# A change to a kernel

A Trainium2 kernel in Tile. Each change is traced through the code before it is run; then its result is given, and at the end why.

## The inputs

From the reference program:

~~~python
kernel_name = 'mk_xattn_ffn_d4_seqx_r4_1cd042'
~~~

The reference program's inputs, by name, type and shape:

~~~text
x: float32 [2, 512, 256]
ctx_1024: float32 [2, 1024, 256]
L0_xattn_cos: float32 [1024, 32]
L0_xattn_sin: float32 [1024, 32]
L0_xattn_ln_lat_g: float32 [256]
L0_xattn_ln_lat_b: float32 [256]
L0_xattn_ln_ctx_g: float32 [256]
L0_xattn_ln_ctx_b: float32 [256]
L0_xattn_Wq: float32 [256, 1024]
L0_xattn_Wkv: float32 [256, 2048]
L0_xattn_Wo: float32 [1024, 256]
L0_xattn_bo: float32 [256]
L0_ffn_w1: float32 [1024, 256]
L0_ffn_conv_w: float32 [1024, 1, 3]
L0_ffn_conv_b: float32 [1024]
L0_ffn_w2: float32 [256, 1024]
L1_xattn_Wq: float32 [256, 256]
L1_xattn_bq: float32 [256]
L1_xattn_Wk: float32 [256, 256]
L1_xattn_bk: float32 [256]
L1_xattn_Wv: float32 [256, 256]
L1_xattn_bv: float32 [256]
L1_xattn_Wo: float32 [256, 256]
L1_xattn_bo: float32 [256]
L1_ffn_w1: float32 [8, 704, 256]
L1_ffn_w2: float32 [8, 256, 704]
L1_ffn_w3: float32 [8, 704, 256]
L1_ffn_new_w1: float32 [1, 704, 256]
L1_ffn_new_w2: float32 [1, 256, 704]
L1_ffn_new_w3: float32 [1, 704, 256]
L1_ffn_gate_weight: float32 [8, 256]
L1_ffn_new_gate_weight: float32 [1, 256]
L1_ffn_gate_bias: float32 [1]
L2_xattn_Wq: float32 [256, 256]
L2_xattn_Wk: float32 [256, 256]
L2_xattn_Wv: float32 [256, 256]
L2_xattn_gru_wih: float32 [768, 256]
L2_xattn_gru_whh: float32 [768, 256]
L2_xattn_gru_bih: float32 [768]
L2_xattn_gru_bhh: float32 [768]
L2_xattn_slot_norm_w: float32 [256]
L2_xattn_input_norm_w: float32 [256]
L2_ffn_Wq: float32 [256, 256]
L2_ffn_bq: float32 [256]
L2_ffn_Wk: float32 [256, 256]
L2_ffn_bk: float32 [256]
L2_ffn_Wv: float32 [256, 256]
L2_ffn_bv: float32 [256]
L2_ffn_Wo: float32 [256, 256]
L2_ffn_bo: float32 [256]
L2_ffn_gW: float32 [256, 8]
L2_ffn_gb: float32 [8]
L2_ffn_W1: float32 [8, 256, 512]
L2_ffn_b1: float32 [8, 512]
L2_ffn_W2: float32 [8, 512, 256]
L2_ffn_b2: float32 [8, 256]
L2_ffn_ln1_g: float32 [256]
L2_ffn_ln1_b: float32 [256]
L2_ffn_ln2_g: float32 [256]
L2_ffn_ln2_b: float32 [256]
L3_xattn_Wq: float32 [256, 256]
L3_xattn_bq: float32 [256]
L3_xattn_Wk: float32 [256, 256]
L3_xattn_bk: float32 [256]
L3_xattn_Wv: float32 [256, 256]
L3_xattn_bv: float32 [256]
L3_ffn_router_weight: float32 [16, 256]
L3_ffn_e_bias: float32 [16]
L3_ffn_gate_w: float32 [16, 128, 256]
L3_ffn_up_w: float32 [16, 128, 256]
L3_ffn_down_w: float32 [16, 256, 128]
L3_ffn_sh_gate_w: float32 [256, 256]
L3_ffn_sh_up_w: float32 [256, 256]
L3_ffn_sh_down_w: float32 [256, 256]
~~~

## The kernel

This version passes the check below. Parts that the changes do not touch are left out, as marked.

~~~python
import math
from contextlib import ExitStack
import concourse.bass as bass
import concourse.tile as tile
from concourse import mybir
from concourse.masks import make_identity
from concourse._compat import with_exitstack
F32 = mybir.dt.float32
F32R = mybir.dt.float32r
BF16 = mybir.dt.bfloat16
I32 = mybir.dt.int32
AF = mybir.ActivationFunctionType
ALU = mybir.AluOpType
AX = mybir.AxisListType
PSUM = bass.MemoryType.PSUM
P = 128
B = 2
N = 512
S = 1024
D = 256
NT = N // P
ST = S // P
MAGIC = 12582912.0
LIMIT = 2e-5
def run(g):
    for _ in g:
        pass
def chain(*gs):
    for g in gs:
        yield from g
def merge(*parts):
    order = []
    for j, (g, n, t0, t1) in enumerate(parts):
        order += [(t0 + (t1 - t0) * (k + 0.5) / n, j) for k in range(n)]
    for _, j in sorted(order):
        next(parts[j][0], None)
        yield
    for p in parts:
        yield from p[0]
def weave(main, side, n=1):
    for _ in main:
        for _ in range(n):
            next(side, None)
    run(side)
class Part:
    def __init__(self, net, es, name):
        self.net, self.nc, self.name = net, net.nc, name
        self.pool = lambda n, bufs=1, **kw: es.enter_context(net.tc.tile_pool(name=name + n, bufs=bufs, reuse_waits="tile", **kw))
        self.wp, self.wk, self.db, self.small = self.pool("w"), self.pool("wk"), self.pool("db", 2), self.pool("sm", 3)
    def ps(self, shape=(P, 512)):
        return self.net.t(self.psA, list(shape), F32, "psA")
    def ps2(self, shape=(P, 1024)):
        return self.net.t(self.psS, list(shape), F32, "psS")
    def parts(self, n, tag):
        return [self.net.t(self.wk, [P, 2, n], F32R, self.name + tag + e) for e in "hl"]
    def to_T(self, y, hi, lo):
        pt = self.ps2((P, 2, 512))
        for c in range(2):
            for t in range(4):
                self.nc.tensor.transpose(pt[:, c, t * P : (t + 1) * P], y[:, t, c * P : (c + 1) * P], self.net.ident)
        self.net.split_into(hi, lo, pt, self.nc.scalar, self.nc.vector)
class Routed(Part):
    def __init__(self, net, es, name, experts, width):
        super().__init__(net, es, name)
        nc = net.nc
        self.experts, self.tiles = experts, (2 * B * N + experts * (P - 1)) // P
        self.width = width
        self.ws = self.pool("ws", 3)
        self.psA, self.psS = self.pool("pa", 2, space=PSUM), self.pool("ps", 3, space=PSUM)
        dram = es.enter_context(net.tc.tile_pool(name=name + "dram", bufs=1, space=bass.MemoryType.DRAM))
        self.rows = dram.tile([B * N, D], F32, tag=name + "rows", name=name + "rows")
        self.outs = dram.tile([self.tiles * P, D], F32, tag=name + "outs", name=name + "outs")
    def table(self, b, y):
        self.nc.sync.dma_start(self.rows[b * N : b * N + N].rearrange("(t p) d -> p t d", p=P), y)
    def assign(self, v):
        net, nc, name = self.net, self.nc, self.name
        T = B * NT
        new = lambda shape, tag, dt=F32: net.t(self.wk, shape, dt, name + tag)
        top, ti, tf = new([P, T, 8], "top"), new([P, T, 8], "ti", mybir.dt.uint32), new([P, T, 8], "tf")
        for t in range(T):
            nc.vector.max(top[:, t, :], v[:, t, :])
            nc.vector.max_index(ti[:, t, :], top[:, t, :], v[:, t, :])
        nc.vector.tensor_copy(tf, ti)
        one = [new([P, T, 16], f"one{k}") for k in range(2)]
        for k in range(2):
            nc.vector.tensor_tensor(one[k], net.iota[:, None, 0:16].to_broadcast([P, T, 16]), tf[:, :, k : k + 1].to_broadcast([P, T, 16]), ALU.is_equal)
        mask, before = new([P, T, 16], "mask"), new([P, T + 1, 16], "before")
# ... lines 88 to 110 left out
        slot = new([P, T, 2], "slot")
# ... lines 112 to 114 left out
        self.slot = new([P, T, 2], "slotu", mybir.dt.uint32)
# ... lines 116 to 130 left out
        E = self.experts - 1
# ... lines 132 to 138 left out
        nc.vector.tensor_copy(self.eid, ef)
        return top
    def run(self, packed, hidden, chunks):
        net, nc, name = self.net, self.nc, self.name
        for i in range(self.tiles):
            x = net.t(self.db, [P, D], F32, name + "x", bufs=3)
            nc.gpsimd.indirect_dma_start(out=x, out_offset=None, in_=self.rows, in_offset=bass.IndirectOffsetOnAxis(ap=self.inv[:, i : i + 1], axis=0))
            e = nc.values_load(
                self.eid[0:1, i : i + 1], engines=[mybir.EngineType.SP], min_val=0, max_val=self.experts - 1,
                skip_runtime_bounds_check_because="a count of experts but one",
            )
            w = net.t(self.ws, [P, self.width], F32, name + "ew")
            nc.sync.dma_start(w, packed[bass.ds(e, 1)].rearrange("o p c -> p (o c)"))
            pt = self.ps((P, 2, P))
            for c in range(2):
                nc.tensor.transpose(pt[:, c, :], x[:, c * P : (c + 1) * P], net.ident)
            xT = net.t(self.db, [P, 2, P], F32, name + "xT")
            nc.scalar.copy(xT, pt)
            h = hidden(w, xT)
            po = self.ps((P, D))
            w2 = w[:, self.width - chunks * D :].rearrange("p (c d) -> p c d", d=D)
            for c in range(chunks):
                nc.tensor.matmul(po, h[:, c, :], w2[:, c, :], start=c == 0, stop=c == chunks - 1)
            o = net.t(self.db, [P, D], F32, name + "oo")
            nc.scalar.copy(o, po)
            nc.scalar.dma_start(self.outs[i * P : (i + 1) * P], o)
    def combine(self, b, acc, cw):
        net, nc = self.net, self.nc
        for t in range(NT):
            for k in range(2):
                u = b * NT + t
                y = net.t(self.db, [P, D], F32, self.name + "y2", bufs=4)
                nc.gpsimd.indirect_dma_start(
                    out=y, out_offset=None, in_=self.outs, in_offset=bass.IndirectOffsetOnAxis(ap=self.slot[:, u, k : k + 1], axis=0)
                )
                nc.vector.scalar_tensor_tensor(acc[:, t, :], y, cw[:, u, k : k + 1], acc[:, t, :], ALU.mult, ALU.add)
class Heads(Part):
    def __init__(self, net, es, name, nk, sets):
# ... lines 177 to 181 left out
        wp = self.wp
        names = ("Wq", "Wk", "Wv", "Wo") if name != "l3" else ("Wq", "Wk", "Wv")
        self.w = {n: net.loadw(wp, stage, f"{name}_{n}", D, D, name + n) for n in names}
        self.bq, self.bk = (net.load(wp, f"{name}_{n}", [P, 2], name + n) for n in ("bq", "bk"))
        self.bv = net.load(wp, name + "_bv", [P, D], name + "bv")
        self.ks = [wp.tile([P, 2, nk], F32R, tag=f"{name}ks{i}", name=f"{name}ks{i}") for i in range(sets)]
        self.qs = [wp.tile([P, 2, 2, N], F32R, tag=f"{name}qs{i}", name=f"{name}qs{i}") for i in range(sets)]
# ... lines 189 to 194 left out
        self.augs = [wp.tile([P, NT, P], F32, tag=f"{name}aug{i}", name=f"{name}aug{i}") for i in range(2)]
        for t in self.augs:
            nc.vector.memset(t, 0.0)
        self.of = {}
    def ps1(self, shape=(P, 512)):
        return self.net.t(self.psM, list(shape), F32, "psM")
    def ctx_T(self, b):
        net, nc = self.net, self.nc
        c = self.parts(S, "c")
        for half in range(2):
            cx = net.t(self.wk, [P, 4, D], F32, self.name + "cx")
            nc.sync.dma_start(cx, net.i["ctx"][b, half * 512 : half * 512 + 512].rearrange("(t p) d -> p t d", p=P))
            cols = slice(half * 512, half * 512 + 512)
            self.to_T(cx, c[0][:, :, cols], c[1][:, :, cols])
            yield
        return c
    def queries_T(self, b):
        net = self.net
        y = net.t(self.wk, [P, NT, D], F32, self.name + "cx")
        net.layernorm(self.small, net.x[b], NT, y)
        yield
        c = [p[:, :, 0:N] for p in self.parts(S, "c")]
        self.to_T(y, *c)
        yield
        return c
    def kv(self, b, c):
        net, nc, nk = self.net, self.nc, self.nk
        kh, kl = self.parts(nk, "k")
        for m in range(2):
            net.proj(self.ps2((P, nk)), kh[:, m, :], kl[:, m, :], self.w["Wk"], m, self.bk, *c)
            yield
        v = net.t(self.wk, [P, nk // P, 16, 32], F32, self.name + "v", bufs=2)
        nc.gpsimd.memset(v[:, :, :, 16:32], 1.0)
        wv = self.w["Wv"]
        for t0 in range(0, nk // P, 4):
            pv = self.ps2((P, 4, D))
            for t in range(4):
                tt = slice((t0 + t) * P, (t0 + t + 1) * P)
                net.mm3(pv[:, t, :], [(c[0][:, k, tt], c[1][:, k, tt], wv[0][:, k, :], wv[1][:, k, :]) for k in range(2)])
            heads = lambda a: a.rearrange("p t (h f) -> p t h f", f=16)
            nc.vector.tensor_tensor(
                v[:, t0 : t0 + 4, :, 0:16], heads(pv), heads(self.bv[:, None, :].to_broadcast([P, 4, D])), ALU.add
            )
            yield
        self.of[b] = [kh, kl, v]
    def q(self, b, c):
        net = self.net
        qh, ql = self.parts(N, "q")
        for m in range(2):
            net.proj(self.ps2((P, N)), qh[:, m, :], ql[:, m, :], self.w["Wq"], m, self.bq, *c)
            yield
        self.of[b] += [qh, ql]
    def stack(self, u):
# ... lines 248 to 251 left out
        for j in range(2):
            nc.vector.memset(q[64 * j + 32 : 64 * j + 34, :, j, :].bitcast(F32), 0.0)
            for dst, parts in ((q[:, :, j, :], (qh, ql, None, qh)), (k, (kh, kh, None, kl))):
                for r, src in enumerate(parts):
                    if src is not None:
                        row, out = quad * 32 + j * 16, 64 * j + 16 * r
                        nc.sync.dma_start(dst[out : out + 16].bitcast(F32), src[row : row + 16].bitcast(F32))
        return q, k, v
    def scores(self, s, q, k, pp, t, j, n0, n1):
        for n in range(n0, n1, 512):
            self.nc.tensor.matmul(s[:, n - n0 : n - n0 + 512], q[:, pp, j, t * P : t * P + P], k[:, pp, n : n + 512], start=True, stop=True)
        return s
    def shift(self, q, pp, v, parts):
        nc = self.nc
# ... lines 266 to 269 left out
        by = lambda a: a.rearrange("p (t j) -> p t j", j=2)
# ... lines 271 to 314 left out
    def exps(self, p, pp, scores):
        s = self.ps2((P, 2, 512))
        for j in range(2):
            scores(s[:, j, :], j)
        self.nc.scalar.activation(p, s, AF.Exp, scale=0.25)
    def softmax(self, put, between=lambda u: []):
        kt = self.nk // P
        ops = {0: self.stack(0)}
        for u in range(-1, 8):
            parts = []
            if u >= 0:
                parts.append((self.attend(u, *ops[u], self.exps, put), kt + 1, 0, 1))
            if u < 7:
                parts.append((self.tops(u + 1, *ops[u + 1][0:2]), 18, 0, 1))
            yield from merge(*parts, *between(u))
            if u < 6:
                ops[u + 2] = self.stack(u + 2)
class Net:
    def __init__(self, tc, ins, out, only=None):
        self.tc = tc
        self.nc = tc.nc
        self.i = ins
        self.out = out
        self.only = only
        self.uid = 0
    def t(self, pool, shape, dt, tag, bufs=None):
        self.uid += 1
        kw = {} if bufs is None else {"bufs": bufs}
        return pool.tile(shape, dt, tag=tag, name=f"{tag}_{self.uid}", **kw)
    def ps(self, shape=(P, 512), dt=F32):
        return self.t(self.psA, list(shape), dt, "psA")
    def ps2(self, shape=(P, 1024), dt=F32):
        return self.t(self.psS, list(shape), dt, "psS")
    def load(self, pool, name, shape, tag, eng=None, src=None, bufs=None):
        w = self.t(pool, shape, F32, tag, bufs)
        (eng or self.nc.sync).dma_start(w, self.i[name] if src is None else src)
        return w
    def split(self, pool, src, shape, tag, bufs=None, hi_eng=None, lo_eng=None):
        hi = self.t(pool, shape, F32R, tag + "h", bufs)
        lo = self.t(pool, shape, F32R, tag + "l", bufs)
        self.split_into(hi, lo, src, hi_eng, lo_eng)
        return hi, lo
    def split_into(self, hi, lo, src, hi_eng=None, lo_eng=None):
        nc = self.nc
        he = hi_eng or nc.vector
        if he is nc.scalar:
            nc.scalar.copy(hi, src)
        else:
            he.tensor_copy(hi, src)
        (lo_eng or nc.vector).tensor_tensor(lo, src, hi.bitcast(F32), ALU.subtract)
    def loadw(self, pool, stage, name, rows, cols, tag, src=None):
        c = rows // P
        s = (self.i[name] if src is None else src).rearrange("(c p) n -> p c n", p=P)
        hi = self.t(pool, [P, c, cols], F32R, tag + "h")
        lo = self.t(pool, [P, c, cols], F32R, tag + "l")
        n = min(cols, 1024 // c)
        for n0 in range(0, cols, n):
            w = self.t(stage, [P, c, n], F32, "wstage")
            m = min(n, cols - n0)
            self.nc.sync.dma_start(w[:, :, 0:m], s[:, :, n0 : n0 + m])
            self.split_into(hi[:, :, n0 : n0 + m], lo[:, :, n0 : n0 + m], w[:, :, 0:m], self.nc.gpsimd, self.nc.gpsimd)
        return hi, lo
    def mm3(self, out, pairs, first=True, last=True):
        n = len(pairs)
        for j, (ah, al, bh, bl) in enumerate(pairs):
            terms = [(ah, bh), (ah, bl), (al, bh)]
            for k, (a, b) in enumerate(terms):
                self.nc.tensor.matmul(out, a, b, start=first and j == 0 and k == 0, stop=last and j == n - 1 and k == 2)
    def hi_over_lo(self, pool, out, src):
        nc = self.nc
        at = self.t(pool, [P, 512], F32R, "hol")
        nc.scalar.activation(at, src, AF.Copy, scale=self.neglo)
        nc.vector.tensor_tensor(out, src, at.bitcast(F32), ALU.add)
    def rsqrt(self, pool, v, n):
# ... lines 389 to 391 left out
        for it in range(4):
# ... lines 393 to 398 left out
            y = z
        return y
    def stats(self, pool, x, nt):
        nc = self.nc
        mv = self.t(pool, [P, nt, 2], F32, "ln_mv")
        for t in range(nt):
            st = self.t(pool, [P, 6], F32, "ln_st")
            nc.vector.bn_stats(st, x[:, t, :])
            nc.vector.bn_aggr(mv[:, t, :], st)
        return mv
    def layernorm(self, pool, x, nt, out, eps=1e-5):
        nc = self.nc
        mv = self.stats(pool, x, nt)
        v = self.t(pool, [P, nt], F32, "ln_v")
        nc.vector.tensor_scalar_add(v, mv[:, :, 1], eps)
        r = self.rsqrt(pool, v, nt)
        for t in range(nt):
            nc.vector.tensor_scalar(out[:, t, :], x[:, t, :], mv[:, t, 0:1], r[:, t : t + 1], ALU.subtract, ALU.mult)
    def rmsnorm(self, pool, x, nt, out, eps):
        nc = self.nc
        mv = self.stats(pool, x, nt)
        v = self.t(pool, [P, nt], F32, "ln_v")
        nc.vector.tensor_tensor(v, mv[:, :, 0], mv[:, :, 0], ALU.mult)
        nc.vector.tensor_tensor(v, v, mv[:, :, 1], ALU.add)
        nc.vector.tensor_scalar_add(v, v, eps)
        r = self.rsqrt(pool, v, nt)
        for t in range(nt):
            nc.vector.tensor_scalar_mul(out[:, t, :], x[:, t, :], r[:, t : t + 1])
    def to_T(self, y, nt, hi, lo, pool=None, g=None, b=None, full=None):
        nc = self.nc
        for c in range(2):
            for t0 in range(0, nt, 4):
                pt = self.ps()
                for t in range(4):
                    nc.tensor.transpose(pt[:, t * P : (t + 1) * P], y[:, t0 + t, c * P : (c + 1) * P], self.ident)
                cols = slice(t0 * P, t0 * P + 512)
                if full is not None:
                    nc.vector.tensor_copy(full[:, c, cols], pt)
                if g is None:
                    nc.scalar.copy(hi[:, c, cols], pt)
                    nc.vector.tensor_tensor(lo[:, c, cols], pt, hi[:, c, cols].bitcast(F32), ALU.subtract)
                else:
                    f = self.t(pool, [P, 512], F32, "toT_f")
                    if b is None:
                        nc.scalar.activation(f, pt, AF.Identity, scale=g[:, c : c + 1])
                    else:
                        nc.scalar.activation(f, pt, AF.Identity, scale=g[:, c : c + 1], bias=b[:, c : c + 1])
                    self.split_into(hi[:, c, cols], lo[:, c, cols], f, lo_eng=nc.gpsimd)
    def run(self):
        tc, nc = self.tc, self.nc
        with ExitStack() as es:
            self.const = es.enter_context(tc.tile_pool(name="const", bufs=1))
            self.small = es.enter_context(tc.tile_pool(name="small", bufs=3, reuse_waits="tile"))
            self.ident = self.const.tile([P, P], F32, tag="ident", name="ident")
            make_identity(nc, self.ident)
            self.identb = self.const.tile([P, P], BF16, tag="identb", name="identb")
            nc.vector.tensor_copy(self.identb, self.ident)
            self.ones = self.const.tile([P, P], F32, tag="ones", name="ones")
            nc.vector.memset(self.ones, 1.0)
            ioi = self.const.tile([P, P], I32, tag="ioi", name="ioi")
            self.iota = self.const.tile([P, P], F32, tag="iota", name="iota")
            nc.gpsimd.iota(ioi, [[1, P]], channel_multiplier=0)
            nc.vector.tensor_copy(self.iota, ioi)
            toi = self.const.tile([P, B * NT], I32, tag="toi", name="toi")
            self.token = self.const.tile([P, B * NT], F32, tag="token", name="token")
            nc.gpsimd.iota(toi, [[P, B * NT]], channel_multiplier=1)
            nc.vector.tensor_copy(self.token, toi)
            self.upper = self.const.tile([P, P], F32, tag="upper", name="upper")
            nc.vector.tensor_scalar(self.upper, self.iota, self.token[:, 0:1], None, ALU.is_gt)
            self.x = []
            for b in range(B):
                x = self.const.tile([P, NT, D], F32, tag=f"x{b}", name=f"x{b}")
                nc.sync.dma_start(x, self.i["x"][b].rearrange("(t p) d -> p t d", p=P))
                self.x.append(x)
            for j, f in enumerate(("l0x", "l0f", "l1x", "l1f", "l2x", "l2f", "l3x", "l3f")):
                if self.only is None or j in self.only:
                    with ExitStack() as el:
                        pool = lambda name, bufs, **kw: el.enter_context(tc.tile_pool(name=f"{f}_{name}", bufs=bufs, reuse_waits="tile", **kw))
                        if f in ("l0x", "l0f", "l3f"):
                            self.small = pool("small", 3)
                            self.psA = pool("psA", 4, space=PSUM)
                            self.psS = pool("psS", 2, space=PSUM)
                        getattr(self, f)()
            for b in range(B):
                nc.sync.dma_start(self.out[b].rearrange("(t p) d -> p t d", p=P), self.x[b])
    def l0x(self):
        tc, nc = self.tc, self.nc
        with ExitStack() as es:
            wp = es.enter_context(tc.tile_pool(name="l0w", bufs=1, reuse_waits="tile"))
            db = es.enter_context(tc.tile_pool(name="l0db", bufs=2, reuse_waits="tile"))
            small = self.small
            gl, bl, gc, bc = (self.load(wp, n, [P, 2], n) for n in ("l0_lat_g", "l0_lat_b", "l0_ctx_g", "l0_ctx_b"))
            cos = self.load(wp, None, [P, ST, 32], "cos", src=self.i["l0_cos"].rearrange("(t p) f -> p t f", p=P))
            sin = self.load(wp, None, [P, ST, 32], "sin", src=self.i["l0_sin"].rearrange("(t p) f -> p t f", p=P))
            onecol = wp.tile([P, 16, 32], F32, tag="onecol", name="onecol")
            nc.vector.memset(onecol, 0.0)
            for h in range(16):
                nc.vector.memset(onecol[:, h, h : h + 1], 1.0)
            g32 = wp.tile([P, 32], F32, tag="g32", name="g32")
            nc.vector.tensor_reduce(g32, self.ident.rearrange("p (g h) -> p h g", g=4), AX.X, ALU.add)
            bsel = wp.tile([16, 16, 64], F32, tag="bsel", name="bsel")
# ... lines 500 to 502 left out
            def head(b):
# ... lines 504 to 513 left out
                for half in range(2):
                    cx = self.t(db, [P, 4, D], F32, "l0y")
                    nc.sync.dma_start(cx, self.i["ctx"][b, half * 512 : half * 512 + 512].rearrange("(t p) d -> p t d", p=P))
                    self.layernorm(small, cx, 4, cx)
                    yield
                    self.to_T(cx, 4, ch[:, :, half * 512 : half * 512 + 512], cl[:, :, half * 512 : half * 512 + 512], db, gc, bc)
                    yield
                st[b] = (lh, ll, ch, cl)
            def prep(b, pair, o):
# ... lines 523 to 528 left out
                wkv = [a[:, 256:768].rearrange("p (c n) -> p c n", c=2) for a in (wh, wl)]
                o["v"] = vv = self.t(db, [P, ST, P], F32, "l0v")
                o["k"] = ks = self.t(db, [P, 2, S], F32R, "l0ks")
                o["q"] = qs = self.t(db, [P, 2, N], F32R, "l0qs")
# ... lines 533 to 574 left out
            def attn(b, pair, o):
# ... lines 576 to 579 left out
                pend = []
                for kc in range(ST):
                    sc = self.ps2()
                    kcs = slice(kc * P, kc * P + P)
# ... lines 584 to 591 left out
                    for j in range(2):
                        nc.tensor.matmul(pav[64 * j : 64 * j + 64, :], o["v"][:, kc, 64 * j : 64 * j + 64], pr[:, j, :], start=kc == 0, stop=kc == ST - 1)
                    pend.append(pr)
                    if kc % 2 == 1:
                        for g in range(4):
                            nc.tensor.matmul(
                                sums[32 * g : 32 * g + 32, :], onecol[:, pair * 2 + g % 2, :], pend[g // 2][:, g % 2, :],
                                start=pair == 0 and kc == 1, stop=pair == 7 and kc == ST - 1,
                            )
                        pend = []
                    yield
                nc.scalar.copy(avs[:, pair, :], pav)
            def tail(b):
# ... lines 605 to 626 left out
                for t in range(NT):
                    nc.vector.tensor_tensor(self.x[b][:, t, :], self.x[b][:, t, :], po[t // 2][:, t % 2, 0:D], ALU.add)
            run(head(0))
            nxt = {}
            run(prep(0, 0, nxt))
            for u in range(16):
                b, pair = divmod(u, 8)
                cur, nxt = nxt, {}
                side = []
                if pair == 7 and b == 0:
                    side = [head(1), prep(1, 0, nxt)]
                elif u < 15:
                    side = [prep(b, pair + 1, nxt)]
                weave(attn(b, pair, cur), chain(*side))
                if pair == 7:
                    run(tail(b))
    def wquant(self, wp, stage, name, rows, cols, tag):
        nc = self.nc
# ... lines 645 to 658 left out
        nc.vector.tensor_scalar(q, junk, 1.0, None, ALU.min)
        return q, m
    def l0f(self):
        tc, nc = self.tc, self.nc
        small = self.small
        with ExitStack() as es:
            wp = es.enter_context(tc.tile_pool(name="f0w", bufs=1, reuse_waits="tile"))
            stage = es.enter_context(tc.tile_pool(name="f0s", bufs=2, reuse_waits="tile"))
            wk = es.enter_context(tc.tile_pool(name="f0wk", bufs=1, reuse_waits="tile"))
            db = es.enter_context(tc.tile_pool(name="f0db", bufs=2, reuse_waits="tile"))
# ... lines 669 to 741 left out
    def l1x(self):
        tc, nc = self.tc, self.nc
        with ExitStack() as es:
            H = Heads(self, es, "l1", S, 3)
# ... lines 746 to 748 left out
            rinv = wp.tile([P, 2, 8], F32, tag="l1rinv", name="l1rinv")
# ... lines 750 to 752 left out
            err = wp.tile([P, 8], F32, tag="l1err", name="l1err")
            def prep(b):
                c = yield from H.ctx_T(b)
                yield from H.kv(b, c)
                c = yield from H.queries_T(b)
                yield from H.q(b, c)
            T = 2 * NT
            def start(q, k, pp, o):
# ... lines 761 to 806 left out
            def refine(q, k, pp, o):
# ... lines 808 to 810 left out
                for e in range(3):
                    for g in range(2):
                        G = slice(g * NT, g * NT + NT)
# ... lines 814 to 821 left out
                        if e == 0:
                            nc.vector.scalar_tensor_tensor(d, sm, -4.0, rn[:, G], ALU.add, ALU.mult)
                        else:
                            a, c = (self.t(small, [P, NT], F32, f"l1e{x}{g}") for x in "ac")
                            nc.vector.tensor_tensor(a, dv[g], dv[g], ALU.mult)
# ... lines 827 to 838 left out
            def relus(p, pp, scores):
                if pp == 0:
                    s = ps2((P, 2, 512))
                    for j in range(2):
                        scores(s[:, j, :], j)
                    nc.scalar.activation(p, s, AF.Relu)
                else:
                    for j in range(2):
                        s = H.ps1()
                        scores(s, j)
                        nc.vector.tensor_scalar_max(p[:, j, :], s, 0.0)
            def put(u, o):
                b, quad = divmod(u, 4)
                nc.vector.tensor_scalar_mul(
                    ots[b][:, :, quad * 64 : quad * 64 + 64].rearrange("p t (g f) -> p t g f", g=4), o[:, :, :, 0:16], 0.25
                )
                e = self.t(small, [P, NT, 4], F32, "l1e")
                nc.vector.tensor_scalar(e, o[:, :, :, 16], 0.25, -1.0, ALU.mult, ALU.add)
                nc.vector.tensor_reduce(err[:, u : u + 1], e, AX.XY, ALU.max, apply_absolute_value=True)
            ots = [self.t(wk, [P, NT, D], F32, f"l1o{b}") for b in range(B)]
            run(prep(0))
            ops, os = {}, {}
            def begin(u):
                ops[u], os[u] = H.stack(u), {}
                yield
                for pp in range(2):
                    yield from start(*ops[u][0:2], pp, os[u])
            def middle(u):
                for pp in range(2):
                    yield from refine(*ops[u][0:2], pp, os[u])
            for u in range(-2, 8):
                parts = []
# ... lines 871 to 876 left out
                if u == 1:
                    parts.append((prep(1), 10, 0, 1))
                run(merge(*parts))
            pt = ps()
            far = self.t(small, [P, 1], F32, "l1far")
# ... lines 882 to 912 left out
            with tc.If(rv > 0):
                for b in range(B):
                    run(prep(b))
                    for quad in range(4):
                        u = b * 4 + quad
                        ops = H.stack(u)
                        for pp in range(2):
                            newton(*ops[0:2], pp)
                        run(H.attend(u, *ops, relus, put))
            for b in range(B):
                oh, ol = (p[:, :, 0:N] for p in H.parts(S, "c"))
# ... lines 924 to 930 left out
    def proj(self, ps, oh, ol, w, m, bias, xh, xl):
        nc = self.nc
        mm = slice(m * P, m * P + P)
        n = oh.shape[-1]
        for n0 in range(0, n, 512):
            cols = slice(n0, n0 + 512)
            self.mm3(ps[:, cols], [(w[0][:, c, mm], w[1][:, c, mm], xh[:, c, cols], xl[:, c, cols]) for c in range(2)])
        if bias is None:
            self.split_into(oh, ol, ps, nc.scalar, nc.vector)
        else:
            nc.scalar.activation(oh, ps, AF.Identity, bias=bias[:, m : m + 1])
            nc.vector.scalar_tensor_tensor(ol, ps, bias[:, m : m + 1], oh.bitcast(F32), ALU.add, ALU.subtract)
    def out_proj(self, b, w, oh, ol, bias):
        nc = self.nc
        if bias is not None:
            nc.gpsimd.tensor_tensor(self.x[b], self.x[b], bias[:, None, :].to_broadcast([P, NT, D]), ALU.add)
        for t in range(NT):
            tt = slice(t * P, t * P + P)
            po = self.ps((P, D))
            self.mm3(po, [(oh[:, c, tt], ol[:, c, tt], w[0][:, c, :], w[1][:, c, :]) for c in range(2)])
            nc.vector.tensor_tensor(self.x[b][:, t, :], self.x[b][:, t, :], po, ALU.add)
    def sparse_tau(self, small, db, q, k, pair):
        nc = self.nc
        T = 2 * NT
# ... lines 955 to 978 left out
        for it in range(3):
# ... lines 980 to 991 left out
            tau = self.newton(small, tau, sm, n, T)
        return mx, tau
    def logits(self, part, out, x, w, bias=None):
        nc = self.nc
        nt, E = out.shape[1:]
        pl = part.ps((P, nt, E))
        for t in range(nt):
            tt = slice(t * P, t * P + P)
            self.mm3(pl[:, t, :], [(x[0][:, c, tt], x[1][:, c, tt], w[0][:, c, :], w[1][:, c, :]) for c in range(2)])
        if bias is None:
            nc.vector.tensor_copy(out, pl)
        else:
            nc.vector.tensor_tensor(out, pl, bias[:, None, :].to_broadcast([P, nt, E]), ALU.add)
    def sigmoid_small(self, pool, x, shape, tag):
        nc = self.nc
        o = self.t(pool, shape, F32, tag)
        nc.scalar.activation(o, x, AF.Tanh, scale=0.5)
        nc.vector.tensor_scalar(o, o, 0.5, 0.5, ALU.mult, ALU.add)
        return o
    def topk_mask(self, pool, v, E, k, tag):
        nc = self.nc
# ... lines 1013 to 1022 left out
        for j in range(k):
            o = mask if j == 0 else one
            nc.vector.tensor_tensor(o, io, f8[:, :, j : j + 1].to_broadcast([P, NT, E]), ALU.is_equal)
            if j:
                nc.vector.tensor_tensor(mask, mask, one, ALU.add)
        return mask
    def rowsum(self, pool, v, tag):
        o = self.t(pool, [P, NT], F32, tag)
        self.nc.vector.tensor_reduce(o, v, AX.X, ALU.add)
        return o
    def l1f(self):
        nc = self.nc
        EP, HC, T = 16, 6, B * NT
        with ExitStack() as es:
            R = Routed(self, es, "f1", 9, 2 * 2 * HC * P + HC * D)
# ... lines 1038 to 1057 left out
            def hidden(w, x):
                h = self.t(R.db, [P, HC, P], F32, "f1h")
                w4 = w[:, 0 : 4 * HC * P].rearrange("p (g k n) -> p g k n", g=2, k=2)
                for c0 in (0, 3):
# ... lines 1062 to 1065 left out
                            for k in range(2):
                                nc.tensor.matmul(s[:, g, c, :], w4[:, g, k, cols], x[:, k, :], start=k == 0, stop=k == 1)
                    th = self.t(R.db, [P, 3, P], F32, "f1th")
                    nc.scalar.activation(th, s[:, 0, 0:3, :], AF.Tanh, scale=0.5)
                    nc.vector.scalar_tensor_tensor(th, th, 1.0, s[:, 0, 0:3, :], ALU.add, ALU.mult)
                    nc.vector.tensor_tensor(h[:, c0 : c0 + 3, :], th, s[:, 1, 0:3, :], ALU.mult)
                return h
            R.run(self.i["f1_w"], hidden, HC)
            for b in range(B):
                R.combine(b, self.x[b], cw)
    def glu(self, db, hh, hl, pg, pu, m):
        nc = self.nc
        th = self.t(db, [P, 512], F32, "glu_t")[0:m]
        nc.scalar.activation(th, pg, AF.Tanh, scale=0.5)
        nc.vector.scalar_tensor_tensor(th, th, 1.0, pg, ALU.add, ALU.mult)
        nc.vector.tensor_tensor(th, th, pu, ALU.mult)
        self.split_into(hh, hl, th, nc.scalar, nc.gpsimd)
    def moe_out(self, b, parts, cw, acc):
        nc = self.nc
        for t in range(NT):
            tt = slice(t * P, t * P + P)
            po = self.ps((P, D))
            self.mm3(po, [(hh[:, tt], hl[:, tt], wh, wl) for hh, hl, wh, wl in parts])
            nc.vector.scalar_tensor_tensor(acc[:, t, :], po, cw[:, t], acc[:, t, :], ALU.mult, ALU.add)
    def l2x(self):
        nc = self.nc
        with ExitStack() as es:
            Q = Part(self, es, "l2")
            wp, wk, db, small = Q.wp, Q.wk, Q.db, Q.small
            Q.psA, psU = Q.pool("pa", 4, space=PSUM), Q.pool("pu", 4, space=PSUM)
            ps = Q.ps
            wq, wkk, wv = (self.loadw(wp, wk, f"l2_W{n}", D, D, f"l2w{n}") for n in "qkv")
            wih = self.loadw(wp, wk, "l2_wih", D, 768, "l2wih")
            whh = self.loadw(wp, wk, "l2_whh", D, 768, "l2whh")
            bih = self.load(wp, "l2_bih", [P, 768], "l2bih")
            bhh = self.load(wp, "l2_bhh", [P, 768], "l2bhh")
            sw = self.load(wp, "l2_sw", [P, 2], "l2sw")
            iw = self.load(wp, "l2_iw", [P, 2], "l2iw")
            nc.gpsimd.tensor_tensor(bih[:, 0:512], bih[:, 0:512], bhh[:, 0:512], ALU.add)
            new = lambda pool, n, tag, dt=F32R: [self.t(pool, [P, 2, n], dt, tag + e) for e in "hl"]
            st = {}
            def to_T(y, out, g=None):
                for c in range(2):
                    pt = ps()
                    for t in range(NT):
                        nc.tensor.transpose(pt[:, t * P : t * P + P], y[:, t, c * P : c * P + P], self.ident)
                    if g is None:
                        self.split_into(out[0][:, c, :], out[1][:, c, :], pt, nc.scalar, nc.vector)
                    else:
                        f = self.t(db, [P, 512], F32, "l2f")
                        nc.scalar.activation(f, pt, AF.Copy, scale=g[:, c : c + 1])
                        self.split_into(out[0][:, c, :], out[1][:, c, :], f, nc.vector, nc.gpsimd)
            def kv(b):
                kk, vv = new(wk, S, f"l2k{b}"), [self.t(wk, [P, ST, D], F32R, f"l2v{b}{e}") for e in "hl"]
                for half in range(2):
                    cx = self.t(wk, [P, 4, D], F32, "l2cx")
                    nc.sync.dma_start(cx, self.i["ctx"][b, half * 512 : half * 512 + 512].rearrange("(t p) d -> p t d", p=P))
                    self.rmsnorm(small, cx, 4, cx, 1e-6)
                    yield
                    c = new(db, N, "l2n")
                    to_T(cx, c, iw)
                    yield
                    cols = slice(half * 512, half * 512 + 512)
                    for m in range(2):
                        self.proj(ps(), kk[0][:, m, cols], kk[1][:, m, cols], wkk, m, None, *c)
                        yield
                    for t0 in (0, 2):
                        pv = ps((P, 2, D))
                        for t in range(2):
                            tt = slice((t0 + t) * P, (t0 + t + 1) * P)
                            self.mm3(pv[:, t, :], [(c[0][:, k, tt], c[1][:, k, tt], wv[0][:, k, :], wv[1][:, k, :]) for k in range(2)])
                        rows = slice(half * 4 + t0, half * 4 + t0 + 2)
                        self.split_into(vv[0][:, rows, :], vv[1][:, rows, :], pv, nc.scalar, nc.vector)
                        yield
                slots = self.t(wk, [P, NT, D], F32, f"l2s{b}")
                self.layernorm(small, self.x[b], NT, slots)
                yield
                st[b] = kk, vv, slots
            def turn(b):
                kk, vv, slots = st[b]
                sn = self.t(wk, [P, NT, D], F32, "l2cx")
                self.rmsnorm(small, slots, NT, sn, 1e-6)
                yield
                n = new(db, N, "l2n")
                to_T(sn, n, sw)
                yield
                q = new(db, N, "l2q")
                for m in range(2):
                    self.proj(ps(), q[0][:, m, :], q[1][:, m, :], wq, m, None, *n)
                    yield
                pu = [self.t(psU, [P, 512], F32, "psU") for _ in range(2)]
                z = [self.t(db, [P, 512], F32, "l2z" + e) for e in "hl"]
                for m in range(ST):
                    mm = slice(m * P, m * P + P)
                    s = ps()
                    self.mm3(s, [(kk[0][:, c, mm], kk[1][:, c, mm], q[0][:, c, :], q[1][:, c, :]) for c in range(2)])
                    nm = self.t(small, [P, 1], F32, "l2nm")
                    nc.vector.tensor_reduce(nm, s, AX.X, ALU.max, negate=True)
                    nc.vector.tensor_scalar_mul(nm, nm, 1.0 / 16)
                    e = self.t(db, [P, 512], F32, "l2e")
                    sm = self.t(small, [P, 1], F32, "l2sm")
                    nc.scalar.activation(e, s, AF.Exp, bias=nm, scale=1.0 / 16, accum_out=sm)
                    r = self.t(small, [P, 1], F32, "l2r")
                    nc.vector.reciprocal(r, sm)
                    a = [self.t(db, [P, 512], F32R, "l2a" + x) for x in "hl"]
                    nc.scalar.activation(a[0], e, AF.Copy, scale=r)
                    nc.vector.scalar_tensor_tensor(a[1], e, r, a[0].bitcast(F32), ALU.mult, ALU.subtract)
                    for k in range(2):
                        if m == 0:
                            nc.gpsimd.tensor_copy(z[k], a[k].bitcast(F32))
                        else:
                            nc.gpsimd.tensor_tensor(z[k], z[k], a[k].bitcast(F32), ALU.add)
                    yield
                    for c in range(2):
                        cc = slice(c * P, c * P + P)
                        self.mm3(pu[c], [(vv[0][:, m, cc], vv[1][:, m, cc], *a)], m == 0, m == ST - 1)
                    yield
                u = new(db, N, "l2n")
                for c in range(2):
                    self.split_into(u[0][:, c, :], u[1][:, c, :], pu[c], nc.scalar, nc.vector)
                h = new(db, N, "l2q")
                to_T(slots, h)
                yield
                pd = ps((P, NT))
                for t in range(NT):
                    for k in range(2):
                        nc.tensor.matmul(pd[:, t : t + 1], z[k][:, t * P : t * P + P], self.ones[:, 0:1], start=k == 0, stop=k == 1)
                rd = self.t(small, [P, NT], F32, "l2rd")
                nc.vector.tensor_scalar_add(rd, pd, 1e-6)
                nc.vector.reciprocal(rd, rd)
                for t in range(NT):
                    tt = slice(t * P, t * P + P)
                    def gates(p, w, i, n0, n1):
                        self.mm3(p, [(i[0][:, c, tt], i[1][:, c, tt], w[0][:, c, n0:n1], w[1][:, c, n0:n1]) for c in range(2)])
                    gx, gh, gn = ps(), ps(), ps((P, 2, D))
                    gates(gx, wih, u, 0, 512)
                    gates(gh, whh, h, 0, 512)
                    gates(gn[:, 0, :], wih, u, 512, 768)
                    gates(gn[:, 1, :], whh, h, 512, 768)
                    rz = self.t(db, [P, 512], F32, "l2rz")
                    nc.vector.scalar_tensor_tensor(rz, gx, rd[:, t : t + 1], bih[:, 0:512], ALU.mult, ALU.add)
                    nc.vector.tensor_tensor(rz, rz, gh, ALU.add)
                    nc.scalar.activation(rz, rz, AF.Tanh, scale=0.5)
                    xn = self.t(db, [P, D], F32, "l2xn")
                    nc.vector.scalar_tensor_tensor(xn, gn[:, 0, :], rd[:, t : t + 1], bih[:, 512:768], ALU.mult, ALU.add)
                    hn = self.t(db, [P, D], F32, "l2hn")
                    nc.vector.tensor_tensor(hn, gn[:, 1, :], bhh[:, 512:768], ALU.add)
                    nc.vector.scalar_tensor_tensor(hn, rz[:, 0:D], 1.0, hn, ALU.add, ALU.mult)
                    nc.vector.scalar_tensor_tensor(hn, hn, 0.5, xn, ALU.mult, ALU.add)
                    n = self.t(db, [P, D], F32, "l2nn")
                    nc.scalar.activation(n, hn, AF.Tanh)
                    nc.gpsimd.tensor_tensor(hn, slots[:, t, :], n, ALU.subtract)
                    nc.vector.scalar_tensor_tensor(hn, rz[:, D : 2 * D], 1.0, hn, ALU.add, ALU.mult)
                    nc.vector.scalar_tensor_tensor(slots[:, t, :], hn, 0.5, n, ALU.mult, ALU.add)
                    yield
            def batch(b):
                yield from kv(b)
                for it in range(3):
                    yield from turn(b)
                nc.gpsimd.tensor_tensor(self.x[b], self.x[b], st[b][2], ALU.add)
            steps = 13 + 3 * 25
            run(merge((batch(0), steps, 0, 0.87), (batch(1), steps, 0.13, 1)))
    def l2f(self):
        tc, nc = self.tc, self.nc
        small = self.small
        E, HID, HC = 8, 512, 4
        with ExitStack() as eo:
            kp = eo.enter_context(tc.tile_pool(name="f2x", bufs=1, reuse_waits="tile"))
            xx = [self.t(kp, [P, NT, D], F32, f"f2xx{b}") for b in range(B)]
            with ExitStack() as es:
                H = Heads(self, es, "f2", N, 3)
                wo = H.w["Wo"]
                bo, g1, b1 = (self.load(H.wp, "f2_" + n, [P, D], "f2" + n) for n in ("bo", "ln1_g", "ln1_b"))
                ys = [self.t(H.wk, [P, NT, D], F32, f"f2y{b}") for b in range(B)]
                ots = [self.t(H.wk, [P, NT, D], F32, f"f2o{b}") for b in range(B)]
                def prep(b):
                    self.layernorm(H.small, self.x[b], NT, ys[b])
                    yield
                    c = H.parts(N, "c")
                    H.to_T(ys[b], *c)
                    nc.gpsimd.tensor_tensor(ys[b], ys[b], bo[:, None, :].to_broadcast([P, NT, D]), ALU.add)
                    yield
                    yield from H.kv(b, c)
                    yield from H.q(b, c)
                def put(u, o):
                    b, quad = divmod(u, 4)
                    r = self.t(H.small, [P, NT, 4, 1], F32, "f2r")
                    nc.vector.reciprocal(r, o[:, :, :, 16:17])
                    for t in range(NT):
                        nc.vector.tensor_tensor(
                            ots[b][:, t, quad * 64 : quad * 64 + 64].rearrange("p (g f) -> p g f", g=4),
                            o[:, t, :, 0:16], r[:, t].to_broadcast([P, 4, 16]), ALU.mult,
                        )
                def finish(b):
                    oh, ol = H.parts(N, "c")
                    H.to_T(ots[b], oh, ol)
                    yield
                    for t0 in range(0, NT, 2):
                        po = H.ps1((P, 2, D))
                        for t in range(2):
                            tt = slice((t0 + t) * P, (t0 + t + 1) * P)
                            self.mm3(po[:, t, :], [(oh[:, c, tt], ol[:, c, tt], wo[0][:, c, :], wo[1][:, c, :]) for c in range(2)])
                        nc.vector.tensor_tensor(ys[b][:, t0 : t0 + 2, :], ys[b][:, t0 : t0 + 2, :], po, ALU.add)
                        yield
                    self.layernorm(H.small, ys[b], NT, xx[b])
                    self.affine(xx[b], g1, b1)
                    yield
                beside = {2: [(prep(1), 8, 0, 1)], 4: [(finish(0), 4, 0, 1)]}
                run(prep(0))
                run(H.softmax(put, lambda u: beside.get(u, [])))
                run(finish(1))
            with ExitStack() as es:
                wp = es.enter_context(tc.tile_pool(name="g2w", bufs=2, reuse_waits="tile"))
                raw = es.enter_context(tc.tile_pool(name="g2r", bufs=2, reuse_waits="tile"))
                wk = es.enter_context(tc.tile_pool(name="g2k", bufs=1, reuse_waits="tile"))
                db = es.enter_context(tc.tile_pool(name="g2d", bufs=2, reuse_waits="tile"))
                self.small = small = es.enter_context(tc.tile_pool(name="g2s", bufs=3, reuse_waits="tile"))
                self.psA = es.enter_context(tc.tile_pool(name="g2pa", bufs=4, reuse_waits="tile", space=PSUM))
                self.psS = es.enter_context(tc.tile_pool(name="g2ps", bufs=2, reuse_waits="tile", space=PSUM))
# ... lines 1285 to 1318 left out
                for e in range(E):
                    w1 = self.loadw(wp, raw, None, D, HID, "f2w1", src=self.i["f2_W1"][e])
                    w2 = self.loadw(wp, raw, None, HID, D, "f2w2", src=self.i["f2_W2"][e])
                    for b in range(B):
                        xh, xl = xs[b]
                        hh = self.t(wk, [P, HC, N], F32R, "f2hh")
                        hl = self.t(wk, [P, HC, N], F32R, "f2hl")
                        for c in range(HC):
                            cols = slice(c * P, c * P + P)
# ... lines 1328 to 1330 left out
                            nc.scalar.activation(h, p, AF.Relu, bias=b1[:, e, c : c + 1])
                            self.split_into(hh[:, c, :], hl[:, c, :], h, nc.vector, nc.gpsimd)
                        self.moe_out(b, [(hh[:, c, :], hl[:, c, :], w2[0][:, c, :], w2[1][:, c, :]) for c in range(HC)], ws[b][:, :, e : e + 1], xx[b])
                for b in range(B):
                    z = self.t(db, [P, NT, D], F32, "f2z")
# ... lines 1336 to 1338 left out
    def affine(self, x, g, b):
        nc = self.nc
        nc.vector.tensor_tensor(x, x, g[:, None, :].to_broadcast([P, NT, D]), ALU.mult)
        nc.gpsimd.tensor_tensor(x, x, b[:, None, :].to_broadcast([P, NT, D]), ALU.add)
    def l3x(self):
        nc = self.nc
        with ExitStack() as es:
            H = Heads(self, es, "l3", S, 3)
            def prep(b):
                c = yield from H.ctx_T(b)
                yield from H.kv(b, c)
                c = yield from H.queries_T(b)
                yield from H.q(b, c)
            def put(u, o):
                b, quad = divmod(u, 4)
                r = self.t(H.small, [P, NT, 4, 1], F32, "l3r")
                nc.vector.reciprocal(r, o[:, :, :, 16:17])
                for t in range(NT):
                    w = self.t(H.small, [P, 4, 16], F32, "l3o")
                    nc.vector.tensor_tensor(w, o[:, t, :, 0:16], r[:, t].to_broadcast([P, 4, 16]), ALU.mult)
                    xs = self.x[b][:, t, quad * 64 : quad * 64 + 64]
                    nc.gpsimd.tensor_tensor(xs, xs, w.rearrange("p g f -> p (g f)"), ALU.add)
            beside = {2: [(prep(1), 11, 0, 1)]}
            run(prep(0))
            run(H.softmax(put, lambda u: beside.get(u, [])))
    def l3f(self):
        tc, nc = self.tc, self.nc
        small = self.small
        E, H = 16, 128
        with ExitStack() as es:
            wp = es.enter_context(tc.tile_pool(name="f3w", bufs=2, reuse_waits="tile"))
            raw = es.enter_context(tc.tile_pool(name="f3r", bufs=2, reuse_waits="tile"))
            wk = es.enter_context(tc.tile_pool(name="f3k", bufs=1, reuse_waits="tile"))
            db = es.enter_context(tc.tile_pool(name="f3d", bufs=2, reuse_waits="tile"))
# ... lines 1373 to 1419 left out
            for e in range(E + 1):
                hc = 1 if e < E else 2
                g, u, d = ("f3_gate", "f3_up", "f3_down") if e < E else ("f3_sgate", "f3_sup", "f3_sdown")
                pick = lambda n: self.i[n][e] if e < E else self.i[n]
                wg = self.loadw(wp, raw, None, D, hc * P, "f3wg", src=pick(g))
                wu = self.loadw(wp, raw, None, D, hc * P, "f3wu", src=pick(u))
                wd = self.loadw(wp, raw, None, hc * P, D, "f3wd", src=pick(d))
                for b in range(B):
                    xh, xl = xs[b]
                    hh = self.t(wp, [P, 2, N], F32R, "f3hh")
                    hl = self.t(wp, [P, 2, N], F32R, "f3hl")
                    for c in range(hc):
                        cols = slice(c * P, c * P + P)
                        pg, pu = self.ps(), self.ps()
                        for p, w in ((pg, wg), (pu, wu)):
                            self.mm3(p, [(w[0][:, k, cols], w[1][:, k, cols], xh[:, k, :], xl[:, k, :]) for k in range(2)])
                        self.glu(db, hh[:, c, :], hl[:, c, :], pg, pu, P)
                    self.moe_out(b, [(hh[:, c, :], hl[:, c, :], wd[0][:, c, :], wd[1][:, c, :]) for c in range(hc)], cws[b][:, :, e : e + 1], self.x[b])
def _col(a):
    return a.reshape(-1, P).T
def _rep(a):
    import numpy as np
    return np.broadcast_to(a.reshape(1, -1), (P, a.size))
def _quads(w):
    s = w.shape
    return w.reshape(-1, 4, 2, 2, 16).swapaxes(1, 2).reshape(s)
def _layout(i):
    import numpy as np
# ... lines 1448 to 1453 left out
    wk, wv = g["L0_xattn_Wkv"][:, :1024], g["L0_xattn_Wkv"][:, 1024:]
# ... lines 1455 to 1490 left out
    for n in ("gate", "up", "down"):
        o["f3_" + n] = f(n + "_w").transpose(0, 2, 1)
        o["f3_s" + n] = f("sh_" + n + "_w").T
    return {k: np.ascontiguousarray(v) for k, v in o.items()}
def _program(nc, arrays, only=None):
    from concourse.tile import TileContext
    ins = {n: nc.dram_tensor(f"in_{n}", a.shape, mybir.dt.from_np(a.dtype), kind="ExternalInput").ap() for n, a in arrays.items()}
    out = nc.dram_tensor("out_0_dram", (B, N, D), F32, kind="ExternalOutput").ap()
    with TileContext(nc, schedule_with_timeline_sim=True) as tc:
        Net(tc, ins, out, only).run()
def kernel(**inputs):
    import concourse.bacc as bacc
    from concourse.bass_utils import run_bass_kernel_spmd
    arrays = _layout(inputs)
    nc = bacc.Bacc("TRN2", target_bir_lowering=False, num_devices=1)
    _program(nc, arrays)
    r = run_bass_kernel_spmd(nc, [{f"in_{n}": a for n, a in arrays.items()}], core_ids=[0])
    return r.results[0]["out_0_dram"]
~~~

## The check

Each version is built for the chip and then run in the instruction-level simulator with its race detector on. The run must end, and the outputs must be finite and agree with the reference within bounds. A version can fail by a data race, a semaphore race, a deadlock, NaN or inf, wrong values, a read of memory that it has not written, or a refusal by the build. The simulator fills memory that was never written with NaN and refuses most reads of bytes that still belong to an earlier tile. Tile gives a tile its slot at its first write; tiles of one tag take their slots in the order in which the code first writes them, while other ready work may be reordered; a deadlock over slots is found when the kernel is built. The race detector takes semaphore waits and drains, with what follows from them, as order. Queue order serves between TensorE's matmuls and transposes, except in the row-tile case below; on another engine it does not order a compute instruction's write after an earlier compute instruction's read, whatever the distance. It also counts as data races, when nothing orders them, two engines on one PSUM bank and 32-partition quadrant, reads included; two matmuls from different row tiles of one tiling mode into one bank and quadrant; and two Pool instructions in which different Q7 cores both read or both write the same 16 partitions, the cores being counted from each operand's start partition. A wait on an engine's compute instruction covers its earlier compute instructions. Most reads of SBUF or PSUM bytes last written under another tensor's name are refused, padding included.

## Change 1, to the kernel above

~~~diff
--- before.py
+++ after.py
@@ -28,6 +28,9 @@
 def chain(*gs):
     for g in gs:
         yield from g
+def pause(n):
+    for _ in range(n):
+        yield
 def merge(*parts):
     order = []
     for j, (g, n, t0, t1) in enumerate(parts):
@@ -1145,17 +1148,18 @@
                 kk, vv, slots = st[b]
                 sn = self.t(wk, [P, NT, D], F32, "l2cx")
                 self.rmsnorm(small, slots, NT, sn, 1e-6)
-                yield
+                yield from pause(5)
                 n = new(db, N, "l2n")
                 to_T(sn, n, sw)
-                yield
+                yield from pause(3)
                 q = new(db, N, "l2q")
                 for m in range(2):
                     self.proj(ps(), q[0][:, m, :], q[1][:, m, :], wq, m, None, *n)
                     yield
+                yield
                 pu = [self.t(psU, [P, 512], F32, "psU") for _ in range(2)]
                 z = [self.t(db, [P, 512], F32, "l2z" + e) for e in "hl"]
-                for m in range(ST):
+                def weights(m):
                     mm = slice(m * P, m * P + P)
                     s = ps()
                     self.mm3(s, [(kk[0][:, c, mm], kk[1][:, c, mm], q[0][:, c, :], q[1][:, c, :]) for c in range(2)])
@@ -1167,7 +1171,7 @@
                     nc.scalar.activation(e, s, AF.Exp, bias=nm, scale=1.0 / 16, accum_out=sm)
                     r = self.t(small, [P, 1], F32, "l2r")
                     nc.vector.reciprocal(r, sm)
-                    a = [self.t(db, [P, 512], F32R, "l2a" + x) for x in "hl"]
+                    a = [self.t(db, [P, 512], F32R, "l2a" + x, bufs=3) for x in "hl"]
                     nc.scalar.activation(a[0], e, AF.Copy, scale=r)
                     nc.vector.scalar_tensor_tensor(a[1], e, r, a[0].bitcast(F32), ALU.mult, ALU.subtract)
                     for k in range(2):
@@ -1175,10 +1179,16 @@
                             nc.gpsimd.tensor_copy(z[k], a[k].bitcast(F32))
                         else:
                             nc.gpsimd.tensor_tensor(z[k], z[k], a[k].bitcast(F32), ALU.add)
+                    return a
+                a = weights(0)
+                yield
+                for m in range(ST):
+                    nxt = weights(m + 1) if m < ST - 1 else None
                     yield
                     for c in range(2):
                         cc = slice(c * P, c * P + P)
                         self.mm3(pu[c], [(vv[0][:, m, cc], vv[1][:, m, cc], *a)], m == 0, m == ST - 1)
+                    a = nxt
                     yield
                 u = new(db, N, "l2n")
                 for c in range(2):
@@ -1223,8 +1233,8 @@
                 for it in range(3):
                     yield from turn(b)
                 nc.gpsimd.tensor_tensor(self.x[b], self.x[b], st[b][2], ALU.add)
-            steps = 13 + 3 * 25
-            run(merge((batch(0), steps, 0, 0.87), (batch(1), steps, 0.13, 1)))
+            steps = 13 + 3 * 33
+            run(merge((batch(0), steps, 0, 0.875), (batch(1), steps, 0.125, 1)))
     def l2f(self):
         tc, nc = self.tc, self.nc
         small = self.small
~~~

### Trace

1. The diff in order.
   - `pause(n)` is a new generator that yields n times.
   - The `yield` after `rmsnorm(small, slots, NT, sn, 1e-6)` becomes five yields. This touches how long tag `l2cx` is held.
   - The `yield` after `to_T(sn, n, sw)` becomes three (tag `l2n`).
   - One yield is added after the `proj` loop (tag `l2q`).
   - The loop body becomes `weights(m)`, called one trip ahead; `l2a` gets `bufs=3`.
   - `a = nxt` rotates the operands of the `pu` matmuls (tag `psU`).
   - `steps` becomes 13 + 3 * 33, with spans 0 to 0.875 and 0.125 to 1.

2. Python names and values. `weights` closes over `kk`, `q` and `z`, all bound before `weights(0)`. It returns its own `a`. For m = 0, `weights(1)` fills `nxt` and the matmuls read a(0). For m = 3 they read a(3) after `weights(4)`. For m = 7, `nxt` is None and the matmuls read a(7), returned at m = 6. `z[k]` is copied at m = 0 and gets seven additions, as before. Start flags are `m == 0` and stop flags `m == ST - 1`, so each `pu` bank has one group. The values are unchanged.

3. Step count. Turn chunks, each being the code run by one `next`:
   - 1 rmsnorm, 2 to 5 empty, 6 `to_T(sn)`, 7 and 8 empty
   - 9 and 10 proj, 11 empty, 12 `weights(0)`
   - 13 + 2m `weights(m + 1)`, 14 + 2m the `pu` matmuls, ending at 28
   - 29 `u` and `h`, 30 to 33 the gates

   That is 33. `kv` has 6 yields per half plus 1, so 13. The total of 112 agrees with the constant.

4. Interleave. Batch 0's chunk T is placed at (T - 0.5) * 0.875 / 112 = (T - 0.5) / 128. Batch 1's chunk c is at 0.125 + (c - 0.5) / 128, so it falls beside T = c + 16. Batch 1 lags by 16 chunks.

5. Does `l2a` with three slots block? At steady overlap, each batch may hold a(m) while making a(m+1), up to four pairs. The fourth write waits for the oldest pair, whose remaining readers are matmuls into that batch's own `pu`. These need only `vv`, the oldest pair and, at m = 0, the batch's own two `psU` banks. They are ready work that may move ahead, so this wait ends.

6. Do `l2q`, `l2z`, `psU` and `l2n` fit in their slots? In batch 0's turn coordinates:
   - `q` lives 9 to 25 and `h` 29 to 33. Batch 1's `q` lives 25 to 41 and its `h` 45 to 49, that is 12 to 16 of the next turn. At most two are live.
   - `z` lives 12 to 30, and batch 1's 28 to 46: two.
   - `pu` lives 14 to 29, and batch 1's 30 to 45: one pair at a time in four banks.
   - `l2n` lives 6 to 10 and 29 to 33. Batch 1's `kv` use is at 5 to 9 and 11 to 15: two.

   Each count stays within the slots, so none of these needs a reader from later code.

7. Space in bytes per partition.
   - Weights: 6 * 2048 + 4 * 6144 + 2 * 3072 = 43008.
   - `wk`: 4096 stage, 32768 keys, 32768 values, 4096 `l2cx`, 8192 slots = 81920.
   - `db` apart from `l2a`: 29696 * 2 = 59392. `l2a`: 2 * 2048 * 3 = 12288.
   - Constants: 5 * 512 + 256 + 8192 + 64 = 11072.

   The sum is 207680. The Trainium skill's SBUF page gives about 208 KiB usable, 212992. The small statistics tiles, some left out in `rsqrt`, are tens of bytes each and have about 5,100 bytes. No refusal shows.

8. `l2cx`. It lives in `wk`, with `bufs=1`, and both batches use it: `cx = self.t(wk, [P, 4, D], F32, "l2cx")` in `kv` and `sn = self.t(wk, [P, NT, D], F32, "l2cx")` in `turn`. By chunk:
   - T = 13: batch 0 ends `kv`.
   - T = 14: batch 0 writes `sn` and takes the only slot. T = 15 to 18 are empty pauses.
   - T = 17: batch 1's chunk 1 issues the DMA into its first `cx`.
   - T = 18: batch 1's chunk 2 runs `to_T(cx, c, iw)`.
   - T = 19: batch 0 runs `to_T(sn, n, sw)`, the last reader of `sn`.

   Is the single slot merely waited for, or is there a cycle?

9. Follow the waits. The DMA into `cx` needs `sn` released, which needs the transposes of `sn` from T = 19. Those write `pt = ps()`, tag `psA`. Batch 1's `to_T(cx)` also takes `pt = ps()` and comes earlier in the code, at T = 18. Tiles of one tag are first written in code order, so batch 0's `pt` cannot be first written before batch 1's, even with a bank free. Batch 1's transposes read `cx`, which cannot be loaded. The ring is: `cx` load → release of `sn` → transposes of `sn` → first write of batch 1's `psA` tile → `cx` load. The `l2n` tiles have the same inverted order, c at 18 and n at 19.

10. Is this new, and could rounding in the sort alter it? Before the change the lag was 0.13 * 88 / 0.87 = 13.15 chunks. Batch 1's load stood at 14.15 and its transpose at 15.15, while batch 0's `to_T(sn)` stood at 15. The `sn` transposes therefore came first, and the load only waited for them. Now T = 18 precedes T = 19 by a full chunk, so a tie broken either way changes nothing. In later turns `sn` lives 1 to 6 and batch 1's 17 to 22, apart; the fault is in the first overlap only.

11. Remaining hazards. Data orders on `a`, `z` and `pu` are dependencies Tile tracks, and GpSimd reads only SBUF there. `a[k].bitcast(F32)` keeps its tile's name and is written before it is read. No race or unwritten read appears.

12. Weighing. The only fault found is the ring through the single `l2cx` slot and the first-write order of `psA`. It follows from code order and does not depend on timing. The forecast is that the build finds a deadlock over slots before anything is simulated. The residual doubt is whether the builder allows a free `psA` bank to be taken out of code order, which the stated rule denies.

Verdict before the run: it deadlocks (chance of passing: 10 in 100).

### Result

The version deadlocked.

~~~text
DeadlockException: Deadlock detected!
Tile l2cx_4775_18565 (needed by I-18566, InstDMACopy from kernel.py::1125) is waiting for a slot of tag 'l2cx' of pool 'l2wk' (bufs=1); all of that tag's slots are held by l2cx_4755_18513.
If the tiles on a line above must be live at the same time, raise bufs= for their tag or give some of them another tag.
  line 1516, in kernel: _program(nc, arrays)
  line 1509, in _program: with TileContext(nc, schedule_with_timeline_sim=True) as tc:
~~~

## Trying a fix

Steps 8 and 9 found this. `l2cx_4775_18565` is batch 1's first `cx`, needed by the DMA I-18566; `l2cx_4755_18513` is batch 0's `sn`, holding the `bufs=1` slot. The transposes of `sn` must precede chunk 17; moving three pauses behind them keeps the lag and needs no space.

~~~diff
--- before.py
+++ after.py
@@ -1149,8 +1149,8 @@
                 sn = self.t(wk, [P, NT, D], F32, "l2cx")
                 self.rmsnorm(small, slots, NT, sn, 1e-6)
-                yield from pause(5)
+                yield from pause(2)
                 n = new(db, N, "l2n")
                 to_T(sn, n, sw)
-                yield from pause(3)
+                yield from pause(6)
                 q = new(db, N, "l2q")
                 for m in range(2):
~~~

`to_T(sn, n, sw)` moves to T = 16, a full chunk before the load at T = 17 and two before its transposes. The turn keeps 33 chunks. `n` now lives 3 to 10, beside batch 1's 5 to 9; its next use starts at 11, so two `l2n` slots suffice. The other lifetimes and the space stay put. The remaining risk is a space refusal or another fault the deadlock hid. Chance of passing: 88 in 100.

The patched version passed the check.

The pass confirms that emitting `to_T(sn, n, sw)` at T = 16 removes the ring; the patched version was not run on a chip. It does not show that the try's "must precede chunk 17" is needed: by code order, being ahead of batch 1's transposes at T = 18 is enough. The patch cures the fault for the check and adds no wait. It gives up three of the five pauses after `rmsnorm` in each turn; the slot stays shared.

## Why change 1 failed

The rule that decides the case is in the check's statement: tiles of one tag are first written in code order. A wait for the single `l2cx` slot is harmless only while the holder's last reader can still run. The message names the `l2cx` half alone; the half through `psA` follows from that rule. The inverted order of the `l2n` tiles is not part of the ring, because the transposes that release `sn` need no write of `n`.

In the earlier kernel the lag was about 13.15 chunks. `to_T(sn)` at 15 preceded batch 1's transposes at 15.15, so the load merely waited.

On a chip. The build stops while the instructions are being ordered, so no program exists and nothing reaches a chip.

The trace in hindsight. Steps 8 and 9 decided it. Steps 4 and 10, recounted, hold: lag 16 now, 13.15 before.

Step 5 is false where it says "At steady overlap, each batch may hold a(m) while making a(m+1), up to four pairs". Batch 0's `l2a` pairs live in turn chunks 12 to 28, and batch 1's in 28 to 44. At most two pairs are live by code order, within three slots.

The byte sum in step 7 recounts to 207680.

The result settles the doubt in step 12. The patched version keeps every tag and `bufs` of the change, so its pass supports steps 7 and 11, and step 5's conclusion that `l2a` does not block, though not its count. It supports step 6 for `l2q`, `l2z` and `psU`; for `l2n` the patch moved `n` from 6 to 10 to 3 to 10, so the step's own count was not tested. Statistics tiles inside `rsqrt` rested on left-out lines.

To carry over. When pauses or a new lag are put into merged generators that share a tag whose slots can all be held at once, as with `bufs=1`, list by chunk the holder's last reader and the other generator's next tile. If that reader and the other's consumer also draw on a common tag, such as `psA`, check that the holder's reader still comes first in code order.
